# A change to a kernel

A Trainium2 kernel in raw Bass. Each change is traced through the code before it is run; then its result is given, and at the end why.

## The inputs

From the reference program:

~~~python
kernel_name = 'mk_flamingo_gated_d1_seqx_r4_5f485a'
~~~

The reference program's inputs, by name, type and shape:

~~~text
x: float32 [4, 512, 1024]
ctx_4096: float32 [4, 64, 1024]
g_xattn: float32 [1]
g_ffn: float32 [1]
L0_xattn_Wq: float32 [4096, 1024]
L0_xattn_Wk: float32 [1024, 1024]
L0_xattn_Wv: float32 [1024, 1024]
L0_xattn_Wd: float32 [1024, 4096]
L0_ffn_w_gate: float32 [512, 1024]
L0_ffn_s_wgate: float32 [512]
L0_ffn_w_up: float32 [512, 1024]
L0_ffn_s_wup: float32 [512]
L0_ffn_w_down: float32 [1024, 512]
L0_ffn_s_wdown: float32 [1024]
L0_ffn_inv_gate: float32 [1024]
L0_ffn_inv_up: float32 [1024]
L0_ffn_inv_inter: float32 [512]
~~~

## The kernel

This version passes the check below. Parts that the changes do not touch are left out, as marked.

~~~python
from contextlib import ExitStack
import numpy as np
import concourse.bass as bass
from concourse import mybir
F32 = mybir.dt.float32
F32R = mybir.dt.float32r
BF16 = mybir.dt.bfloat16
ACT = mybir.ActivationFunctionType
ALU = mybir.AluOpType
AX_X = mybir.AxisListType.X
P = 128
BATCH, SEQ, DIM = 4, 512, 1024
HEADS, KV_HEADS, HD, KEYS = 32, 8, 128, 64
FFN = 512
HALVES = 2
EC = DIM // P
FC = FFN // P
HTOK = BATCH * SEQ // HALVES
HTILES = HTOK // P
TILES = HALVES * HTILES
PTILES = SEQ // P
HKEYS = BATCH * KEYS // HALVES
PAIRS = HEADS // 2
GROUPS = KV_HEADS
HB = BATCH // HALVES
BT = SEQ // P
UPG = 2 * HB
UNITS = GROUPS * UPG
OPG = HB * 2 * BT
VPG = 8
WDS = 3
CH = 512
# ... lines 33 to 40 stand in the diff
QMAX = 127.0
LIMIT = 10.0
MASKED = -3.0e38
# ... lines 44 to 63 left out
def gated_block(nc, x, ctx_t, g_att, g_ffn, wq_t, wk_t, wv_t, wd_t, wg_t, wu_t, wo_t,
                s_gate, s_up, s_down, inv_gate, inv_up, inv_inter, consts, out):
    kv_dram = nc.dram_tensor("kv_scratch", (HALVES * GROUPS, P, 3, HKEYS), F32, kind="Internal").ap()
    x1_dram = nc.dram_tensor("x1_scratch", (TILES, P, DIM), F32, kind="Internal").ap()
    root = ExitStack()
    with root:
        def sem(name):
            return root.enter_context(nc.semaphore(name))
        def sb(stack, name, shape, dt):
            return stack.enter_context(nc.sbuf_tensor(name, [P] + shape, dt))
# ... lines 74 to 98 left out
        with ExitStack() as s:
# ... lines 100 to 110 left out
            wq_hi = sb(s, "wq_hi", [2, EC * 256], F32R)
# ... lines 112 to 114 left out
            wd_hi = sb(s, "wd_hi", [WDS, CH], F32R)
            with ExitStack() as over:
                wd_raw = sb(over, "wd_raw", [WDS, CH], F32)
            wd_lo = sb(s, "wd_lo", [WDS, CH], F32R)
            rot = sb(s, "rot", [2, 2, CH], F32)
            red = sb(s, "red", [3, 2 * BT], F32)
            xn = sb(s, "xn", [DIM], F32)
# ... lines 122 to 130 stand in the diff
            ib = sb(s, "ib", [2, FFN], BF16)
            qi = sb(s, "qi", [2, FC, P], BF16)
            xi = sb(s, "xi", [2, FFN], F32)
            sb(s, "gap_a", [TO_XT - FAR], F32)
            xa = sb(s, "xa", [2, DIM], F32)
# ... lines 136 to 146 stand in the diff
            v_sd = sb(s, "v_sd", [DIM], F32)
# ... lines 148 to 154 stand in the diff
        eps_set, gate_done = sem("eps_set"), sem("gate_done")
        ctx_hi_done = sem("ctx_hi_done")
        ctx_lo_done = [sem("ctx_lo_done0"), sem("ctx_lo_done1")]
# ... lines 158 to 164 left out
        norm2_done = sem("norm2_done")
        xt_ps, xt_hi_done, xt_lo_done = sem("xt_ps"), sem("xt_hi_done"), sem("xt_lo_done")
        wq_in = [sem(f"wq_in{k}") for k in range(2)]
        wd_in = [sem(f"wd_in{k}") for k in range(WDS)]
# ... lines 169 to 171 left out
        qa_done, q_done = sem("qa_done"), sem("q_done")
        ropea_done, ropeb_done, rope_done = sem("ropea_done"), sem("ropeb_done"), sem("rope_done")
        s_done, mask_done, max_done, sub_done, exp_done = sem("s_done"), sem("mask_done"), sem("max_done"), sem("sub_done"), sem("exp_done")
        sum_done, rcp_done, share_done, p_done = sem("sum_done"), sem("rcp_done"), sem("share_done"), sem("p_done")
        pt_ps, pt_hi_done, pt_lo_done = sem("pt_ps"), sem("pt_hi_done"), sem("pt_lo_done")
        vw_ps, vw_hi_done, vw_lo_done = sem("vw_ps"), sem("vw_hi_done"), sem("vw_lo_done")
# ... lines 178 to 184 stand in the diff
        amax_done, imax_done = sem("amax_done"), sem("imax_done")
        scale_done, inv_done, rg_done, ru_done = sem("scale_done"), sem("inv_done"), sem("rg_done"), sem("ru_done")
        tg_ps, tu_ps, qg_done, qu_done = sem("tg_ps"), sem("tu_ps"), sem("qg_done"), sem("qu_done")
# ... lines 188 to 193 left out
        Q_BANK, S_BANK, T_BANK, O_BANK, V_BANK = 0, 2, 3, 4, 6
# ... lines 195 to 208 left out
            if t < 3:
                return rot[:, t - 1, :, :].rearrange("p a n -> p (a n)")
            return far[:, 2 * (t - 3), :]
# ... lines 212 to 218 stand in the diff
            def load_ctx(c):
                rows = slice(c * EC // 2, (c + 1) * EC // 2)
                sp.dma_start(ctx[:, rows, :], ctx_t[:, rows, :]).then_inc(ctx_in[c], 16)
            load_ctx(0)
            for b in range(KVB):
# ... lines 224 to 232 left out
                if b == 1:
                    sp.dma_start(gates[:, 0:1], g_att.partition_broadcast(P)).then_inc(gate_in, 16)
                    sp.dma_start(gates[:, 1:2], g_ffn.partition_broadcast(P)).then_inc(gate_in, 16)
                sp.dma_start(acc[:, b, :], x[b, :, :]).then_inc(x_in[b], 16)
            def load_wq(pair):
                dst = wq_raw[:, pair % 2, :].rearrange("p (c j h d) -> p c j h d", j=2, h=2, d=64)
                src = wq_t[pair % PAIRS, :, :].rearrange("p (c h j d) -> p c h j d", h=2, j=2, d=64)
                for h in range(2):
                    for j in range(2):
                        sp.dma_start(dst[:, :, j, h, :], src[:, :, h, j, :]).then_inc(wq_in[pair % 2], 16)
            def load_wd(v):
                g, n, p, hd = (v // VPG) % GROUPS, (v % VPG) // 4, (v // 2) % 2, v % 2
                k = 2 * n + hd
                sp.dma_start(wd_raw[:, v % WDS, :], wd_t[2 * g + p, :, k * CH:(k + 1) * CH]).then_inc(wd_in[v % WDS], 16)
# ... lines 247 to 249 left out
            def store(part, src):
                for h in range(HALVES):
                    sp.dma_start(kv_dram[h * GROUPS:(h + 1) * GROUPS, :, part, :].rearrange("g p k -> p g k"),
                                 src[:, :, h * HKEYS:(h + 1) * HKEYS]).then_inc(kv_store, 16)
# ... lines 254 to 264 left out
            def load_k(gg):
                for r in range(2):
                    for j in range(2):
                        src = kv_dram[gg, j * 64:(j + 1) * 64, 0, :].rearrange("p (b k) -> p b k", b=HB)
                        dst = kblk[r * 64:(r + 1) * 64, j, 1:3, :] if r else kblk[0:64, j, 0:4:3, :]
                        sp.dma_start(dst, src).then_inc(k_in, 16)
# ... lines 271 to 278 left out
            def next_values(gg):
                if gg < HALVES * GROUPS:
                    sp.wait_ge(vw_ps, VPG * gg)
                    load_v(gg)
            def store_rows(half, t):
                sp.wait_ge(o_done, (half * GROUPS + GROUPS - 1) * OPG + (t // BT) * 2 * BT + BT + t % BT + 1)
                sp.dma_start(x1_dram[half * HTILES + t, :, :], acc[:, t, :]).then_inc(x1_store[t], 16)
            load_k(0)
            load_v(0)
            for half in range(HALVES):
                for u in range(UNITS):
                    unit, gg = half * UNITS + u, half * GROUPS + u // UPG
                    if u % 2 == 0 and unit // 2 + 1 < HALVES * PAIRS:
                        if unit >= 2:
                            sp.wait_ge(q_done, unit)
# ... lines 294 to 310 left out
                    if u == 3 and half == 1:
                        for t in range(HTILES):
                            sp.wait_ge(x1_store[t], 16)
                            sp.wait_ge(part_done, TILES + t + 1)
                            sp.dma_start(acc[:, t, :], x[HTILES + t, :, :]).then_inc(x_in[t], 16)
                if half == 0:
                    sp.wait_ge(part_done, TILES)
# ... lines 318 to 320 left out
                    sp.wait_ge(s_done, UNITS)
# ... lines 322 to 324 left out
                    next_values(GROUPS)
                    sp.wait_ge(xt_ps, HTILES + 1)
                    sp.dma_start(xn[:, :], x[TILES - 1, :, :]).then_inc(xl_in[HTILES - 1], 16)
                    sp.wait_ge(o_ps, GROUPS * OPG - 2 * BT)
                    for t in range(3, HTILES - 1):
                        sp.dma_start(rows_of(1, t), x[HTILES + t, :, :]).then_inc(xl_in[t], 16)
                    for t in range(HTILES):
# ... lines 332 to 345 stand in the diff
                sp.wait_ge(x1_store[n % HTILES], 16 * (n // HTILES + 1))
                sp.dma_start(xa[:, n % 2, :], x1_dram[n, :, :]).then_inc(xa_in[n % 2], 16)
            def load_sum(n):
                if there(n - 2):
                    sp.wait_ge(sum2_done, n - 1)
                sp.dma_start(xb[:, n % 2, :], x1_dram[n, :, :]).then_inc(xb_in[n % 2], 16)
# ... lines 352 to 363 stand in the diff
            for k in range(4):
                sp.wait_ge(out_store[k], 16 * (TILES // 4))
        @block.tensor
        def _(pe):
            def three(dst, a_hi, a_lo, b_hi, b_lo, start, stop):
                pe.matmul(dst, a_hi, b_hi, start=start, stop=False)
                pe.matmul(dst, a_hi, b_lo, start=False, stop=False)
# ... lines 371 to 398 left out
            def turn_rows(half, t):
# ... lines 400 to 402 left out
                if half == 1 and t == 0:
                    pe.wait_ge(ropeb_done, UNITS)
                if half == 1 and t == BT:
                    pe.wait_ge(o_done, GROUPS * OPG)
                if half == 1 and t == BT + 1:
                    pe.wait_ge(vw_lo_done, 2 * GROUPS * VPG)
# ... lines 409 to 411 left out
            def queries(unit, part):
                half, b, pair, slot = unit // UNITS, unit % 2, unit // 2, (unit // 2) % 2
                j, c = part // 4, part % 4
                if j == 0 and c == 0:
                    if unit % UNITS < 2:
                        pe.wait_ge(xt_lo_done, half * HTILES + (b + 1) * BT)
# ... lines 418 to 428 left out
                if c == 3:
                    ins.then_inc(q_done if j else qa_done, 1)
            def score(unit):
# ... lines 432 to 442 left out
            def turn_probs(unit):
                pe.wait_ge(p_done, unit + 1)
                if unit:
                    pe.wait_ge(pt_lo_done, unit)
                for t in range(BT):
                    ins = pe.transpose(p_turned[:, t * P:(t + 1) * P], prob[:, 2 * t:2 * t + 2, :].rearrange("p a b -> p (a b)"), ident)
                ins.then_inc(pt_ps, 1)
            def values(gg, i):
                v, hd = gg * VPG + i, i % 2
                if i == 0:
                    pe.wait_ge(v_in, 32 * (gg + 1))
                pe.wait_ge(wd_lo_done, v + 1)
                if v >= 2:
                    pe.wait_ge(vw_lo_done, 2 * (v - 1))
                keys = slice(hd * KEYS, hd * KEYS + HKEYS)
                three(bank(V_BANK + i % 2), v_t[:, 0, keys], v_t[:, 1, keys], wd_hi[:, v % WDS, :], wd_lo[:, v % WDS, :],
                      True, True).then_inc(vw_ps, 1)
            def outputs(gg, c):
# ... lines 461 to 467 left out
                cols, dst = slice(n * CH, (n + 1) * CH), bank(O_BANK + c % 2)
# ... lines 469 to 474 left out
            def slot(half, u):
# ... lines 476 to 548 left out
                if kind == 3:
# ... lines 550 to 557 left out
                    if filled:
                        outputs(gg - 1, 15)
                    turn_probs(unit - 2)
                    queries(unit, 3)
                    score(unit - 1)
                    queries(unit, 4)
                    values(gg, 4)
                    queries(unit, 5)
# ... lines 566 to 606 stand in the diff
                for ec in range(EC):
                    ins = pe.matmul(bank(4), qg[:, n % 2, ec, :], wg[:, ec, :], start=(ec == 0), stop=(ec == EC - 1))
                ins.then_inc(g_ps, 1)
            def up(n):
                if n == 0:
                    pe.wait_ge(fw_in[1], 16)
# ... lines 613 to 618 left out
            def down(n):
                if n == 0:
                    pe.wait_ge(fw_in[2], 16)
# ... lines 622 to 627 left out
            def turn_gate(n):
                pe.wait_ge(rg_done, n + 1)
                for ec in range(EC):
                    ins = pe.transpose(bank(0, 2)[:, ec * P:(ec + 1) * P], xg[:, n % 2, ec * P:(ec + 1) * P], ident)
                ins.then_inc(tg_ps, 1)
            def turn_up(n):
                pe.wait_ge(ru_done, n + 1)
                for ec in range(EC):
                    ins = pe.transpose(bank(2, 2)[:, ec * P:(ec + 1) * P], xu[:, n % 2, ec * P:(ec + 1) * P], ident)
                ins.then_inc(tu_ps, 1)
            def turn_inter(n):
                pe.wait_ge(ri_done, n + 1)
                if there(n - 1):
                    pe.wait_ge(r_done, n)
# ... lines 642 to 648 stand in the diff
                    gate(s - 1)
                    up(s - 1)
                if there(s):
                    turn_gate(s)
                if there(s - 2):
                    turn_inter(s - 2)
                if there(s):
                    turn_up(s)
        @block.scalar
        def _(act):
            def split_ctx(c):
                rows = slice(c * EC // 2, (c + 1) * EC // 2)
                act.wait_ge(ctx_in[c], 16)
                act.activation(ctx_hi[:, rows, :], ctx[:, rows, :], ACT.Copy).then_inc(ctx_hi_done, 1)
# ... lines 663 to 669 left out
            def split_wq(pair, k):
                cols = slice(k * CH, (k + 1) * CH)
                act.wait_ge(wq_in[pair % 2], 64 * (pair // 2 + 1))
                act.activation(wq_hi[:, pair % 2, cols], wq_raw[:, pair % 2, cols], ACT.Copy).then_inc(wq_hi_done, 1)
            def split_wd(v):
                if v < HALVES * GROUPS * VPG:
                    act.wait_ge(wd_in[v % WDS], 16 * (v // WDS + 1))
                    act.activation(wd_hi[:, v % WDS, :], wd_raw[:, v % WDS, :], ACT.Copy).then_inc(wd_hi_done, 1)
# ... lines 678 to 690 left out
            def root(n, half):
                act.wait_ge(stat_done, HTILES * n)
                act.activation(newton[:, 0, :], mv[:, half * HTILES:(half + 1) * HTILES, 1], ACT.Sqrt, bias=eps[:, 0:1]).then_inc(root_done, 1)
            root(1, 0)
            act.wait_ge(gate_in, 32)
            act.activation(gates[:, :], gates[:, :], ACT.Tanh).then_inc(gate_done, 1)
            def copy_rows(half, t):
                act.wait_ge(xt_ps, half * HTILES + t + 1)
                act.activation(xt_hi[:, :, t * P:(t + 1) * P],
                               turn_banks(half, t).rearrange("p (c n) -> p c n", c=EC), ACT.Copy).then_inc(xt_hi_done, 1)
            def copy_probs(unit):
                p, b, gg = (unit // HB) % 2, unit % HB, unit // UPG
                act.wait_ge(pt_ps, unit + 1)
                if gg >= 1:
                    act.wait_ge(o_ps, (gg - 1) * OPG + (b + 1) * 2 * BT)
                act.activation(pt_hi[:, p, b, :], p_turned, ACT.Copy).then_inc(pt_hi_done, 1)
            def copy_values(gg, i):
                n, p, hd = i // 4, (i // 2) % 2, i % 2
                act.wait_ge(vw_ps, gg * VPG + i + 1)
                if gg >= 1:
                    act.wait_ge(o_ps, (gg - 1) * OPG + (3 + n) * BT)
                cols = slice(n * CH, (n + 1) * CH)
                for bl in range(HB):
                    rows = slice(64 * ((hd + bl) % 2), 64 * ((hd + bl) % 2) + 64)
                    act.activation(vw_hi[rows, p, bl, cols], bank(V_BANK + i % 2)[rows, :], ACT.Copy).then_inc(vw_hi_done, 1)
            def exponential(unit):
                act.wait_ge(sub_done, unit + 1)
                act.activation(prob[:, :, :], prob[:, :, :], ACT.Exp, scale=SCALE).then_inc(exp_done, 1)
# ... lines 719 to 721 left out
            def slot(half, u):
# ... lines 723 to 754 left out
                if kind == 3:
# ... lines 756 to 761 left out
                    copy_probs(unit - 2)
                    next_wq(unit, 3)
                    split_wd(VPG * gg + 6)
                    exponential(unit - 1)
                    copy_values(gg, 4)
                    copy_values(gg, 5)
                if half == 0 and u == UNITS - 2:
# ... lines 769 to 797 stand in the diff
                    act.wait_ge(xg_done, n - 1)
                    act.wait_ge(xu_done, n - 1)
                if n == HTILES:
                    act.wait_ge(norm2_done, 2)
                act.activation(yb[:, n % 2, :], xa[:, n % 2, :], ACT.Identity, scale=rstd2[:, n:n + 1],
                               bias=shift2[:, n:n + 1]).then_inc(y_done, 1)
            def evacuate_gate(n):
                act.wait_ge(tg_ps, n + 1)
                act.activation(qg[:, n % 2, :, :].rearrange("p c n -> p (c n)"), bank(0, 2), ACT.Copy, bias=-MAGIC).then_inc(qg_done, 1)
            def evacuate_up(n):
                act.wait_ge(tu_ps, n + 1)
                act.activation(qu[:, n % 2, :, :].rearrange("p c n -> p (c n)"), bank(2, 2), ACT.Copy, bias=-MAGIC).then_inc(qu_done, 1)
# ... lines 810 to 812 left out
            def round_rows(n):
                act.wait_ge(inv_done, n + 1)
                act.activation(xg[:, n % 2, :], xg[:, n % 2, :], ACT.Copy, scale=sc[:, n % 2, 4:5], bias=MAGIC).then_inc(rg_done, 1)
                act.activation(xu[:, n % 2, :], xu[:, n % 2, :], ACT.Copy, scale=sc[:, n % 2, 5:6], bias=MAGIC).then_inc(ru_done, 1)
            def round_inter(n):
                act.wait_ge(iinv_done, n + 1)
                act.activation(xi[:, n % 2, :], xi[:, n % 2, :], ACT.Copy, scale=sc[:, n % 2, 7:8], bias=MAGIC).then_inc(ri_done, 1)
            def silu(n):
                act.wait_ge(go_done, n + 1)
# ... lines 822 to 830 stand in the diff
                    evacuate_gate(s - 1)
                    evacuate_up(s - 1)
                if there(s + 1):
                    rows(s + 1)
                if there(s):
                    round_rows(s)
                if there(s - 2):
# ... lines 838 to 843 stand in the diff
                pool.tensor_tensor(dst, full, hi.bitcast(F32), ALU.subtract).then_inc(done, 1)
            pool.wait_ge(ctx_hi_done, 2)
            lower(ctx_lo[:, EC // 2:, :], ctx[:, EC // 2:, :], ctx_hi[:, EC // 2:, :], ctx_lo_done[1])
            def split_wq(pair, k):
                cols = slice(k * CH, (k + 1) * CH)
                pool.wait_ge(wq_hi_done, 4 * pair + k + 1)
                lower(wq_lo[:, pair % 2, cols], wq_raw[:, pair % 2, cols], wq_hi[:, pair % 2, cols], wq_lo_done)
            def split_wd(v):
                if v < HALVES * GROUPS * VPG:
                    pool.wait_ge(wd_hi_done, v + 1)
                    lower(wd_lo[:, v % WDS, :], wd_raw[:, v % WDS, :], wd_hi[:, v % WDS, :], wd_lo_done)
# ... lines 855 to 857 left out
            def add_turned(unit):
                pool.wait_ge(ropeb_done, unit + 1)
                pool.tensor_tensor(rot[:, 0, :, :], rot[:, 0, :, :], rot[:, 1, :, :], ALU.add).then_inc(rope_done, 1)
            def slot(half, u):
# ... lines 862 to 870 left out
                if kind == 1:
# ... lines 872 to 874 left out
                    if unit > 1:
                        split_wd(VPG * gg + 1)
                        split_wd(VPG * gg + 2)
                if kind == 2:
# ... lines 879 to 884 stand in the diff
                    split_wd(VPG * gg + 4)
                    next_wq(unit, 2)
                    split_wd(VPG * gg + 5)
                    next_wq(unit, 3)
                    split_wd(VPG * gg + 6)
            for t in range(BT):
                split_wq(0, t)
                if t < WDS:
                    split_wd(t)
            for half in range(HALVES):
                for u in range(UNITS):
                    slot(half, u)
# ... lines 897 to 905 stand in the diff
                    pool.wait_ge(tu_ps, n - 1)
                pool.tensor_tensor(xu[:, n % 2, :], yb[:, n % 2, :], v_iu[:, :], ALU.mult).then_inc(xu_done, 1)
# ... lines 908 to 911 left out
            def scale_inter(n):
                pool.wait_ge(ib_done, n + 1)
                if there(n - 2):
                    pool.wait_ge(ti_ps, n - 1)
                pool.tensor_tensor(xi[:, n % 2, :], ib[:, n % 2, :], v_ii[:, :], ALU.mult).then_inc(xi_done, 1)
            def add_rows(n):
# ... lines 918 to 924 stand in the diff
                    scale_up(s)
                if there(s - 2):
# ... lines 927 to 929 left out
        def _(dve):
            dve.memset(eps[:, 0:1], EPS).then_inc(eps_set, 1)
            def lower(dst, full, hi, done):
                dve.tensor_tensor(dst, full, hi.bitcast(F32), ALU.subtract).then_inc(done, 1)
# ... lines 934 to 938 left out
            def kv_rows(m):
# ... lines 940 to 948 left out
                src, a, b = (v.rearrange("p (g d) -> p g d", g=2) for v in (bank(m % 2)[:, 0:KVC], kv_a[:, :], kv_b[:, :]))
                dve.tensor_tensor(a, src, kcos, ALU.mult).then_inc(small_done, 1)
                for d, e in ((slice(0, 64), slice(64, 128)), (slice(64, 128), slice(0, 64))):
                    dve.tensor_tensor(b[:, :, d], src[:, :, e], ksin[:, :, d], ALU.mult).then_inc(small_done, 1)
                small += 3
                dve.wait_ge(small_done, small)
                dve.tensor_tensor(kv_a[:, :], kv_a[:, :], kv_b[:, :], ALU.add).then_inc(kv_dve, 1)
# ... lines 956 to 965 left out
            def aggregate(half, parts):
                dve.wait_ge(part_done, parts)
                for t in range(half * HTILES, (half + 1) * HTILES):
                    dve.bn_aggr(mv[:, t, :], stat[:, 2 * t:2 * t + 2, :]).then_inc(stat_done, 1)
            def reciprocal_root(n, half, done):
# ... lines 971 to 976 left out
                dve.scalar_tensor_tensor(out=newton[:, 2, :], in0=mv[:, half * HTILES:(half + 1) * HTILES, 1], scalar=eps[:, 0:1],
                                         in1=newton[:, 2, :], op0=ALU.add, op1=ALU.mult).then_inc(small_done, 1)
                dve.wait_ge(small_done, small + 3)
                dve.tensor_scalar(newton[:, 2, :], newton[:, 2, :], -0.5, 1.5, ALU.mult, ALU.add).then_inc(small_done, 1)
# ... lines 981 to 984 left out
            def second_norm(n, half):
                reciprocal_root(n, half, rstd2)
                tiles = slice(half * HTILES, (half + 1) * HTILES)
                dve.scalar_tensor_tensor(out=shift2[:, tiles], in0=mv[:, tiles, 0], scalar=-1.0, in1=rstd2[:, tiles],
                                         op0=ALU.mult, op1=ALU.mult).then_inc(norm2_done, 1)
# ... lines 990 to 1008 left out
            def normalise(half, t):
                tile = half * HTILES + t
                if half == 0:
                    if t == HTILES - 1:
                        dve.wait_ge(xt_ps, 1)
                    src = acc[:, t, :]
                else:
                    dve.wait_ge(xl_in[t], 16)
                    src = rows_of(half, t)
                dve.tensor_scalar(rows_of(half, t), src, mv[:, tile, 0:1], rstd1[:, tile:tile + 1],
                                  ALU.subtract, ALU.mult).then_inc(xn_done, 1)
            def lower_rows(half, t):
                dve.wait_ge(xt_hi_done, half * HTILES + t + 1)
                lower(xt_lo[:, :, t * P:(t + 1) * P], turn_banks(half, t).rearrange("p (c n) -> p c n", c=EC),
                      xt_hi[:, :, t * P:(t + 1) * P], xt_lo_done)
# ... lines 1024 to 1029 left out
            def turn_second(unit):
                dve.wait_ge(q_done, unit + 1)
                if unit:
                    dve.wait_ge(rope_done, unit)
                dve.tensor_tensor(rot[:, 1, :, :], bank(Q_BANK + 1).unsqueeze(1).broadcast_to([P, 2, SEQ]),
                                  cst[:, C_ROPE:C_ROPE + 2 * SEQ].rearrange("p (a n) -> p a n", a=2), ALU.mult).then_inc(ropeb_done, 1)
            def softmax_a(unit):
# ... lines 1037 to 1048 left out
            def softmax_b(unit):
# ... lines 1050 to 1058 left out
            def lower_probs(unit):
                p, b = (unit // HB) % 2, unit % HB
                dve.wait_ge(pt_hi_done, unit + 1)
                lower(pt_lo[:, p, b, :], p_turned, pt_hi[:, p, b, :], pt_lo_done)
            def lower_values(gg, i):
                n, p, hd = i // 4, (i // 2) % 2, i % 2
                cols = slice(n * CH, (n + 1) * CH)
                for bl in range(HB):
                    rows = slice(64 * ((hd + bl) % 2), 64 * ((hd + bl) % 2) + 64)
                    dve.wait_ge(vw_hi_done, 2 * (gg * VPG + i) + bl + 1)
                    lower(vw_lo[rows, p, bl, cols], bank(V_BANK + i % 2)[rows, :], vw_hi[rows, p, bl, cols], vw_lo_done)
            def add(gg, c):
                b, n, t = c // (2 * BT), (c // BT) % 2, c % BT
                tile, cols = b * BT + t, slice(n * CH, (n + 1) * CH)
                dve.wait_ge(o_ps, gg * OPG + c + 1)
                if gg % GROUPS == 0 and n == 0:
                    dve.wait_ge(x_in[tile], 16 * (gg // GROUPS + 1))
                dve.tensor_tensor(acc[:, tile, cols], bank(O_BANK + c % 2), acc[:, tile, cols], ALU.add).then_inc(o_done, 1)
            def new_statistics(half, tiles):
                for t in tiles:
                    dve.wait_ge(o_done, (half * GROUPS + GROUPS - 1) * OPG + (t // BT) * 2 * BT + BT + t % BT + 1)
                    statistics(half * HTILES + t, acc[:, t, :])
            def slot(half, u):
# ... lines 1082 to 1150 left out
                if half == 0 and u == UNITS - 1:
                    reciprocal_root(2, 1, rstd1)
                if half == 1 and u == 1:
                    new_statistics(0, range(0, BT))
                if half == 1 and u == 2:
                    new_statistics(0, range(BT, HTILES))
# ... lines 1157 to 1213 stand in the diff
                dve.wait_ge(y_done, n + 1)
                if there(n - 2):
                    dve.wait_ge(tg_ps, n - 1)
                dve.tensor_tensor(xg[:, n % 2, :], yb[:, n % 2, :], v_ig[:, :], ALU.mult).then_inc(xg_done, 1)
# ... lines 1218 to 1222 left out
            def scales(n):
                k = n % 2
                dve.wait_ge(xu_done, n + 1)
                greatest(sc[:, k, 1:2], xu[:, k, :], amax_done)
                dve.wait_ge(amax_done, 2 * n + 2)
                dve.tensor_scalar(sc[:, k, 2:4], sc[:, k, 0:2], 1.0 / QMAX, 1e-8, ALU.mult, ALU.max).then_inc(scale_done, 1)
                dve.wait_ge(scale_done, n + 1)
                dve.reciprocal(sc[:, k, 4:6], sc[:, k, 2:4]).then_inc(inv_done, 1)
            def scale_of_inter(n):
                k = n % 2
                dve.wait_ge(imax_done, n + 1)
                dve.tensor_scalar(sc[:, k, 6:7], sc[:, k, 6:7], 1.0 / QMAX, 1e-8, ALU.mult, ALU.max).then_inc(iscale_done, 1)
                dve.wait_ge(iscale_done, n + 1)
                dve.reciprocal(sc[:, k, 7:8], sc[:, k, 6:7]).then_inc(iinv_done, 1)
                dve.tensor_tensor(gscale[:, k:k + 1], sc[:, k, 6:7], gates[:, 1:2], ALU.mult).then_inc(ogate_done, 1)
            def out_rows(n):
                dve.wait_ge(ogate_done, n + 1)
                if there(n - 4):
                    dve.wait_ge(out_store[n % 4], 16 * (n // 4))
                dve.wait_ge(dn_ps, n + 1)
                dve.scalar_tensor_tensor(out=result(n), in0=bank(6, 2), scalar=gscale[:, n % 2:n % 2 + 1], in1=v_sd[:, :],
                                         op0=ALU.mult, op1=ALU.mult).then_inc(r_done, 1)
# ... lines 1245 to 1251 stand in the diff
            def up_rows(n):
                k = n % 2
# ... lines 1254 to 1268 stand in the diff
                    greatest(sc[:, s % 2, 6:7], xi[:, s % 2, :], imax_done)
                if there(s - 3):
                    out_rows(s - 3)
                if there(s - 2):
                    scale_of_inter(s - 2)
# ... lines 1274 to 1279 stand in the diff
    from concourse.bass_utils import run_bass_kernel_spmd
    def rows(w, n):
        return np.ascontiguousarray(np.asarray(w).T.reshape(n, P, -1).transpose(1, 0, 2))
    a = {}
    a["x"] = np.ascontiguousarray(np.asarray(x).reshape(TILES, P, DIM))
    a["ctx_t"] = rows(np.asarray(ctx_4096).reshape(BATCH * KEYS, DIM), EC)
# ... lines 1286 to 1301 left out
~~~

## The check

Each version is built for the chip and then run in the instruction-level simulator with its race detector on. The run must end, and the outputs must be finite and agree with the reference within bounds. A version can fail by a data race, a semaphore race, a deadlock, NaN or inf, wrong values, a read of memory that it has not written, or a refusal by the build. The simulator fills memory that was never written with NaN and refuses most reads of bytes that still belong to an earlier tile.

## Change 1, to the kernel above

~~~diff
--- before.py
+++ after.py
@@ -33,8 +33,8 @@
 KVC = 256
 KVB = 2 * DIM // KVC
 TO_XT = 8 * CH + 8 * DIM + 4 * P + 2 * (HKEYS + KEYS) + CH
-FAR = 5 * DIM + 11 * FFN + FC * P
-NEAR = 7 * DIM + 18
+FAR = 6 * DIM + 10 * FFN
+NEAR = 14 * DIM + 3 * FFN + 24
 SCALE = floatSCALE = float(HD) ** -0.5
 EPS = 1e-5
 MAGIC = 12582912.0
@@ -122,9 +122,7 @@
             acc = sb(s, "acc", [HTILES, DIM], F32)
         with ExitStack() as s:
             xb = sb(s, "xb", [2, DIM], F32)
-            res = sb(s, "res", [2, DIM], F32)
-            qg = sb(s, "qg", [2, EC, P], BF16)
-            qu = sb(s, "qu", [2, EC, P], BF16)
+            res = sb(s, "res", [4, DIM], F32)
             go = sb(s, "go", [2, FFN], F32)
             uo = sb(s, "uo", [2, FFN], F32)
             sl = sb(s, "sl", [2, FFN], F32)
@@ -136,11 +134,10 @@
             yb = sb(s, "yb", [2, DIM], BF16)
             xg = sb(s, "xg", [2, DIM], F32)
             xu = sb(s, "xu", [2, DIM], F32)
+            qg = sb(s, "qg", [2, EC, P], BF16)
+            qu = sb(s, "qu", [2, EC, P], BF16)
             sc = sb(s, "sc", [2, 8], F32)
             gscale = sb(s, "gscale", [2], F32)
-            sb(s, "gap_b", [EC * HTOK - NEAR], F32)
-            wg = sb(s, "wg", [EC, FFN], BF16)
-            wu = sb(s, "wu", [EC, FFN], BF16)
             wo = sb(s, "wo", [FC, DIM], BF16)
             v_ig = sb(s, "v_ig", [DIM], F32)
             v_iu = sb(s, "v_iu", [DIM], F32)
@@ -148,7 +145,10 @@
             v_ii = sb(s, "v_ii", [FFN], F32)
             v_sg = sb(s, "v_sg", [FFN], F32)
             v_su = sb(s, "v_su", [FFN], F32)
-            res_far = sb(s, "res_far", [2, DIM], F32)
+            sb(s, "gap_b", [2 * EC * HTOK - NEAR], F32)
+            wg = sb(s, "wg", [EC, FFN], BF16)
+            sb(s, "gap_c", [EC * 256], F32)
+            wu = sb(s, "wu", [EC, FFN], BF16)
         cst_in, kcst_in, gate_in = sem("cst_in"), sem("kcst_in"), sem("gate_in")
         ctx_in = [sem("ctx_in0"), sem("ctx_in1")]
         kv_in = [sem("kv_in0"), sem("kv_in1")]
@@ -178,7 +178,7 @@
         o_ps, o_done = sem("o_ps"), sem("o_done")
         x1_store = [sem(f"x1_store{t}") for t in range(HTILES)]
         fw_in = [sem("fw_in0"), sem("fw_in1"), sem("fw_in2")]
-        fv_in, fs_in = sem("fv_in"), sem("fs_in")
+        fv_in, fs_in, fp_in = sem("fv_in"), sem("fs_in"), sem("fp_in")
         xa_in = [sem("xa_in0"), sem("xa_in1")]
         xb_in = [sem("xb_in0"), sem("xb_in1")]
         y_done, xg_done, xu_done = sem("y_done"), sem("xg_done"), sem("xu_done")
@@ -212,7 +212,7 @@
         def there(n):
             return 0 <= n < TILES
         def result(n):
-            return (res if n % 4 < 2 else res_far)[:, n % 2, :]
+            return res[:, n % 4, :]
         block = root.enter_context(nc.Block())
         @block.sync
         def _(sp):
@@ -332,14 +332,16 @@
                         store_rows(0, t)
             sp.wait_ge(q_done, HALVES * UNITS)
             sp.wait_ge(x1_store[0], 16)
+            sp.dma_start(xa[:, 0, :], x1_dram[0, :, :]).then_inc(xa_in[0], 16)
+            for dst, src in ((v_ig, inv_gate), (v_iu, inv_up)):
+                sp.dma_start(dst[:, :], src.partition_broadcast(P)).then_inc(fp_in, 16)
             sp.wait_ge(x1_store[1], 16)
-            for k in range(2):
-                sp.dma_start(xa[:, k, :], x1_dram[k, :, :]).then_inc(xa_in[k], 16)
-            for dst, src in ((v_ig, inv_gate), (v_iu, inv_up), (v_sd, s_down), (v_ii, inv_inter)):
-                sp.dma_start(dst[:, :], src.partition_broadcast(P)).then_inc(fv_in, 16)
+            sp.dma_start(xa[:, 1, :], x1_dram[1, :, :]).then_inc(xa_in[1], 16)
             for dst, src in ((v_sg, s_gate), (v_su, s_up)):
                 sp.dma_start(dst[:, :], src.partition_broadcast(P)).then_inc(fs_in, 16)
-            for t in range(HTILES):
+            for dst, src in ((v_ii, inv_inter), (v_sd, s_down)):
+                sp.dma_start(dst[:, :], src.partition_broadcast(P)).then_inc(fv_in, 16)
+            for t in range(BT):
                 store_rows(1, t)
             def load_rows(n):
                 sp.wait_ge(y_done, n - 1)
@@ -352,12 +354,16 @@
             def store_out(n):
                 sp.wait_ge(sum2_done, n + 1)
                 sp.dma_start(out[n, :, :], result(n)).then_inc(out_store[n % 4], 16)
-            for s in range(-1, TILES + 5):
+            load_rows(2)
+            load_rows(3)
+            for t in range(BT, HTILES):
+                store_rows(1, t)
+            for s in range(1, TILES + 5):
                 if there(s - 5):
                     store_out(s - 5)
                 if there(s - 3):
                     load_sum(s - 3)
-                if there(s + 3) and s + 3 >= 2:
+                if there(s + 3):
                     load_rows(s + 3)
             for k in range(2):
                 sp.wait_ge(xa_in[k], 16 * (TILES // 2))
@@ -566,41 +572,10 @@
                     queries(unit, 6)
                     values(gg, 5)
                     queries(unit, 7)
-            def last_outputs(half):
-                unit, gg = (half + 1) * UNITS, (half + 1) * GROUPS
-                turn_probs(unit - 2)
-                values(gg - 1, 6)
-                outputs(gg - 1, 0)
-                values(gg - 1, 7)
-                outputs(gg - 1, 1)
-                score(unit - 1)
-                outputs(gg - 1, 2)
-                if half == 0:
-                    turn_rows(1, 0)
-                for c in range(3, 6):
-                    outputs(gg - 1, c)
-                if half == 0:
-                    turn_rows(1, 1)
-                outputs(gg - 1, 6)
-                if half == 0:
-                    turn_rows(1, 2)
-                outputs(gg - 1, 7)
-                turn_probs(unit - 1)
-                for c in range(8, 13):
-                    outputs(gg - 1, c)
-                if half == 0:
-                    turn_rows(1, 3)
-                for c in range(13, 16):
-                    outputs(gg - 1, c)
-            for t in range(BT):
-                turn_rows(0, t)
-            for half in range(HALVES):
-                for u in range(UNITS):
-                    slot(half, u)
-                last_outputs(half)
             def gate(n):
                 if n == 0:
                     pe.wait_ge(fw_in[0], 16)
+                    pe.wait_ge(o_done, HALVES * GROUPS * OPG)
                 pe.wait_ge(qg_done, n + 1)
                 if there(n - 1):
                     pe.wait_ge(go_done, n)
@@ -642,7 +617,45 @@
                 for c in range(FC):
                     ins = pe.transpose(bank(6)[:, c * P:(c + 1) * P], xi[:, n % 2, c * P:(c + 1) * P], ident)
                 ins.then_inc(ti_ps, 1)
-            for s in range(TILES + 4):
+            def last_outputs(half):
+                unit, gg = (half + 1) * UNITS, (half + 1) * GROUPS
+                turn_probs(unit - 2)
+                values(gg - 1, 6)
+                outputs(gg - 1, 0)
+                values(gg - 1, 7)
+                outputs(gg - 1, 1)
+                score(unit - 1)
+                outputs(gg - 1, 2)
+                if half == 0:
+                    turn_rows(1, 0)
+                for c in range(3, 6):
+                    outputs(gg - 1, c)
+                if half == 0:
+                    turn_rows(1, 1)
+                outputs(gg - 1, 6)
+                if half == 0:
+                    turn_rows(1, 2)
+                outputs(gg - 1, 7)
+                turn_probs(unit - 1)
+                if half == 1:
+                    turn_gate(0)
+                for c in range(8, 11):
+                    outputs(gg - 1, c)
+                if half == 1:
+                    turn_up(0)
+                for c in range(11, 13):
+                    outputs(gg - 1, c)
+                if half == 0:
+                    turn_rows(1, 3)
+                for c in range(13, 16):
+                    outputs(gg - 1, c)
+            for t in range(BT):
+                turn_rows(0, t)
+            for half in range(HALVES):
+                for u in range(UNITS):
+                    slot(half, u)
+                last_outputs(half)
+            for s in range(1, TILES + 4):
                 if there(s - 3):
                     down(s - 3)
                 if there(s - 1):
@@ -769,29 +782,6 @@
                     root(2, 1)
                 if half == 1 and u == 3:
                     root(3, 0)
-            def last_outputs(half):
-                unit, gg = (half + 1) * UNITS, (half + 1) * GROUPS
-                copy_probs(unit - 2)
-                copy_values(gg - 1, 6)
-                split_wd(VPG * gg - 1)
-                copy_values(gg - 1, 7)
-                exponential(unit - 1)
-                if half == 0:
-                    for t in range(3):
-                        copy_rows(1, t)
-                copy_probs(unit - 1)
-                if half == 0:
-                    copy_rows(1, 3)
-            for t in range(BT):
-                copy_rows(0, t)
-                split_wq(0, t)
-                if t < WDS:
-                    split_wd(t)
-            for half in range(HALVES):
-                for u in range(UNITS):
-                    slot(half, u)
-                last_outputs(half)
-            act.wait_ge(norm2_done, 1)
             def rows(n):
                 act.wait_ge(xa_in[n % 2], 16 * (n // 2 + 1))
                 if there(n - 2):
@@ -822,9 +812,36 @@
                 if there(n - 2):
                     act.wait_ge(it_done, n - 1)
                 act.activation(sl[:, n % 2, :], go[:, n % 2, :], ACT.Silu).then_inc(sl_done, 1)
-            rows(0)
-            root(4, 1)
-            for s in range(TILES + 3):
+            def last_outputs(half):
+                unit, gg = (half + 1) * UNITS, (half + 1) * GROUPS
+                copy_probs(unit - 2)
+                copy_values(gg - 1, 6)
+                split_wd(VPG * gg - 1)
+                copy_values(gg - 1, 7)
+                if half == 1:
+                    act.wait_ge(norm2_done, 1)
+                    rows(0)
+                exponential(unit - 1)
+                if half == 1:
+                    rows(1)
+                if half == 0:
+                    for t in range(3):
+                        copy_rows(1, t)
+                if half == 1:
+                    round_rows(0)
+                copy_probs(unit - 1)
+                if half == 0:
+                    copy_rows(1, 3)
+            for t in range(BT):
+                copy_rows(0, t)
+                split_wq(0, t)
+                if t < WDS:
+                    split_wd(t)
+            for half in range(HALVES):
+                for u in range(UNITS):
+                    slot(half, u)
+                last_outputs(half)
+            for s in range(1, TILES + 3):
                 if there(s - 3):
                     evacuate_inter(s - 3)
                 if there(s - 1):
@@ -838,6 +855,8 @@
                     round_inter(s - 2)
                 if there(s - 1):
                     silu(s - 1)
+                if s == 3:
+                    root(4, 1)
         @block.gpsimd
         def _(pool):
             def lower(dst, full, hi, done):
@@ -879,6 +898,10 @@
                     add_turned(unit - 1)
                     next_wq(unit, 0)
                     next_wq(unit, 1)
+                    if half == 1 and u == UNITS - 2:
+                        pool.wait_ge(q_done, unit)
+                        pool.dma_start(wg[:, :, :].rearrange("p c n -> p (c n)"), wg_t).then_inc(fw_in[0], 16)
+                        pool.dma_start(wu[:, :, :].rearrange("p c n -> p (c n)"), wu_t).then_inc(fw_in[1], 16)
                 if kind == 3:
                     split_wd(VPG * gg + 3)
                     add_turned(unit - 1)
@@ -897,9 +920,8 @@
                 add_turned((half + 1) * UNITS - 1)
                 split_wd((half + 1) * GROUPS * VPG - 1)
             pool.wait_ge(q_done, HALVES * UNITS)
-            for k, (dst, src) in enumerate(((wg, wg_t), (wu, wu_t), (wo, wo_t))):
-                pool.dma_start(dst[:, :, :].rearrange("p c n -> p (c n)"), src).then_inc(fw_in[k], 16)
-            pool.wait_ge(fv_in, 16 * 4)
+            pool.dma_start(wo[:, :, :].rearrange("p c n -> p (c n)"), wo_t).then_inc(fw_in[2], 16)
+            pool.wait_ge(fp_in, 32)
             def scale_up(n):
                 pool.wait_ge(y_done, n + 1)
                 if there(n - 2):
@@ -918,7 +940,10 @@
                 pool.wait_ge(r_done, n + 1)
                 pool.wait_ge(xb_in[n % 2], 16 * (n // 2 + 1))
                 pool.tensor_tensor(result(n), result(n), xb[:, n % 2, :], ALU.add).then_inc(sum2_done, 1)
-            for s in range(TILES + 5):
+            scale_up(0)
+            scale_up(1)
+            pool.wait_ge(fv_in, 32)
+            for s in range(2, TILES + 5):
                 if there(s - 5):
                     add_rows(s - 5)
                 if there(s):
@@ -1157,57 +1182,6 @@
                     aggregate(0, TILES + HTILES)
                 if half == 1 and u == UPG + 1:
                     second_norm(3, 0)
-            def last_outputs(half):
-                unit, gg = (half + 1) * UNITS, (half + 1) * GROUPS
-                turn_second(unit - 1)
-                lower_probs(unit - 2)
-                lower_values(gg - 1, 6)
-                add(gg - 1, 0)
-                lower_values(gg - 1, 7)
-                add(gg - 1, 1)
-                if half == 0:
-                    normalise(1, 0)
-                softmax_a(unit - 1)
-                add(gg - 1, 2)
-                if half == 0:
-                    lower_rows(1, 0)
-                add(gg - 1, 3)
-                add(gg - 1, 4)
-                softmax_b(unit - 1)
-                if half == 0:
-                    normalise(1, 1)
-                add(gg - 1, 5)
-                if half == 0:
-                    normalise(1, 2)
-                    lower_rows(1, 1)
-                add(gg - 1, 6)
-                if half == 0:
-                    lower_rows(1, 2)
-                add(gg - 1, 7)
-                lower_probs(unit - 1)
-                for c in range(8, 13):
-                    add(gg - 1, c)
-                    if half == 0 and c == 11:
-                        normalise(1, 3)
-                    if half == 1 and c < 12:
-                        new_statistics(1, [c - 8])
-                if half == 0:
-                    lower_rows(1, 3)
-                for c in range(13, 16):
-                    add(gg - 1, c)
-            dve.wait_ge(gate_done, 1)
-            for t in range(BT):
-                normalise(0, t)
-            for t in range(BT):
-                lower_rows(0, t)
-            for half in range(HALVES):
-                for u in range(UNITS):
-                    slot(half, u)
-                last_outputs(half)
-            new_statistics(1, range(BT, HTILES))
-            aggregate(1, 2 * TILES)
-            second_norm(4, 1)
-            dve.wait_ge(fv_in, 16 * 4)
             def greatest(top, src, done):
                 dve.tensor_reduce(top, src, AX_X, ALU.max, apply_absolute_value=True).then_inc(done, 1)
             def scale_gate(n):
@@ -1245,7 +1219,7 @@
             def gate_rows(n):
                 k = n % 2
                 if n == 0:
-                    dve.wait_ge(fs_in, 16 * 2)
+                    dve.wait_ge(fs_in, 32)
                 dve.wait_ge(g_ps, n + 1)
                 dve.scalar_tensor_tensor(out=go[:, k, :], in0=bank(4), scalar=sc[:, k, 2:3], in1=v_sg[:, :],
                                          op0=ALU.mult, op1=ALU.mult).then_inc(go_done, 1)
@@ -1254,15 +1228,70 @@
                 dve.wait_ge(u_ps, n + 1)
                 dve.scalar_tensor_tensor(out=uo[:, k, :], in0=bank(5), scalar=sc[:, k, 3:4], in1=v_su[:, :],
                                          op0=ALU.mult, op1=ALU.mult).then_inc(uo_done, 1)
-            for s in range(TILES + 4):
-                if there(s):
-                    scale_gate(s)
-                if there(s):
-                    dve.wait_ge(xg_done, s + 1)
-                    greatest(sc[:, s % 2, 0:1], xg[:, s % 2, :], amax_done)
+            def front(n):
+                scale_gate(n)
+                dve.wait_ge(xg_done, n + 1)
+                greatest(sc[:, n % 2, 0:1], xg[:, n % 2, :], amax_done)
+            def last_outputs(half):
+                unit, gg = (half + 1) * UNITS, (half + 1) * GROUPS
+                turn_second(unit - 1)
+                lower_probs(unit - 2)
+                lower_values(gg - 1, 6)
+                add(gg - 1, 0)
+                lower_values(gg - 1, 7)
+                add(gg - 1, 1)
+                if half == 0:
+                    normalise(1, 0)
+                softmax_a(unit - 1)
+                add(gg - 1, 2)
+                if half == 0:
+                    lower_rows(1, 0)
+                add(gg - 1, 3)
+                add(gg - 1, 4)
+                softmax_b(unit - 1)
+                if half == 0:
+                    normalise(1, 1)
+                add(gg - 1, 5)
+                if half == 1:
+                    dve.wait_ge(fp_in, 32)
+                    front(0)
+                if half == 0:
+                    normalise(1, 2)
+                    lower_rows(1, 1)
+                add(gg - 1, 6)
+                if half == 0:
+                    lower_rows(1, 2)
+                if half == 1:
+                    scales(0)
+                add(gg - 1, 7)
+                lower_probs(unit - 1)
+                for c in range(8, 13):
+                    add(gg - 1, c)
+                    if half == 0 and c == 11:
+                        normalise(1, 3)
+                if half == 1:
+                    front(1)
+                if half == 0:
+                    lower_rows(1, 3)
+                for c in range(13, 16):
+                    add(gg - 1, c)
+                if half == 1:
+                    scales(1)
+            dve.wait_ge(gate_done, 1)
+            for t in range(BT):
+                normalise(0, t)
+            for t in range(BT):
+                lower_rows(0, t)
+            for half in range(HALVES):
+                for u in range(UNITS):
+                    slot(half, u)
+                last_outputs(half)
+            for s in range(1, TILES + 4):
+                if there(s) and s >= 2:
+                    front(s)
                 if there(s - 2):
                     limit(s - 2)
-                if there(s):
+                if there(s) and s >= 2:
                     scales(s)
                 if there(s - 2):
                     dve.wait_ge(xi_done, s - 1)
@@ -1274,6 +1303,12 @@
                 if there(s - 1):
                     gate_rows(s - 1)
                     up_rows(s - 1)
+                if s < 3:
+                    new_statistics(1, range((s - 1) * BT, s * BT))
+                if s == 2:
+                    aggregate(1, 2 * TILES)
+                if s == 4:
+                    second_norm(4, 1)
 def kernel(x, ctx_4096, g_xattn, g_ffn, L0_xattn_Wq, L0_xattn_Wk, L0_xattn_Wv, L0_xattn_Wd, L0_ffn_w_gate, L0_ffn_s_wgate,
            L0_ffn_w_up, L0_ffn_s_wup, L0_ffn_w_down, L0_ffn_s_wdown, L0_ffn_inv_gate, L0_ffn_inv_up, L0_ffn_inv_inter):
     import concourse.bacc as bacc
~~~

### Trace

1. Hunks in order.
- Constants: FAR and NEAR are recomputed.
- FFN layout: `res` grows to 4 rows, `res_far` goes, `qg`/`qu` move behind `xu`, and `wg` and `wu` move to the end behind `gap_b`, with a new `gap_c` between them.
- Semaphores: `fp_in` is new. `result` indexes `res[:, n % 4, :]`.
- sync: xa[0], then `v_ig`/`v_iu` on `fp_in`, xa[1], `fs_in`, `fv_in`; `load_rows(2)` and `(3)` come between two groups of `store_rows(1, t)`; the loop starts at s=1.
- tensor: `last_outputs` moves below the FFN functions and gains `turn_gate(0)` and `turn_up(0)` for half 1; `gate(0)` waits on `o_done`.
- scalar: `rows(0)`, `rows(1)`, `round_rows(0)` enter `last_outputs`; `root(4, 1)` moves to s=3.
- gpsimd: wg and wu are loaded in slot 62; `scale_up(0)` and `(1)` are hoisted; the `fv_in` wait moves.
- vector: `front` and `scales` for 0 and 1 enter `last_outputs`; the last statistics move to s=1, 2 and 4; the `fv_in` wait is removed.

2. Layout before `xa`. xb 2·DIM + res 4·DIM = 6·DIM. go, uo, sl make 6·FFN, ib 1, qi 1, xi 2, so 10·FFN. FAR is 6·DIM + 10·FFN, so `xa` still starts at TO_XT.

3. Layout after `xa`. xa 2, yb 1, xg 2, xu 2, qg 1, qu 1, wo 2, v_ig, v_iu, v_sd 3: 14·DIM. v_ii, v_sg, v_su: 3·FFN. sc and gscale are 16 + 2 words, yet NEAR has 24. Is this a miscount? Rounding the 8 bytes of gscale to 32 gives 16 + 8 = 24. With that rounding `gap_b` is 16384 − 15896 = 488 words and `wg` begins exactly at TO_XT + 2·EC·HTOK. Without it `wg` would begin 24 bytes early. The allocator's rounding is not printed, and the Trainium skill does not say; a small risk stays.

4. What lies under wg and wu? Lines 100 to 110 are left out, but the names and sizes fit xt_hi and xt_lo (8192 words each) followed by the printed `wq_hi` of 2 × 2048 words. wg (8·512 bf16 = 2048 words) then covers wq_hi slot 0, `gap_c` skips slot 1, and wu covers slot 0 of the next wq buffer. The unseen lines 112 to 114 decide which name that buffer has; it is slot 0 in either case.

5. Is slot 0 dead when wg loads? The branch runs at half 1, u=30, unit 62, after `pool.wait_ge(q_done, unit)`, so units 0 to 61 have finished. Units 62 and 63 are pair 31, slot 1; pair 30 was slot 0's last user. On sync, unit 62 would load pair 32, but `unit // 2 + 1 < HALVES * PAIRS` is 32 < 32, false. Pair 30's splits preceded its queries. The wait cannot stall by itself: the `add_turned(61)` just before it waits for `ropeb_done` 62, which `turn_second(61)` gives only after q_done 62. Closed.

6. Is the xt area dead when the other buffers are written? sync waits `q_done` 64 before the xa and vector loads; pool waits the same before wo. yb follows xa_in; xg and xu follow y_done and fp_in; qg and qu follow the transposes. Queries are the printed readers of xt, so this closes.

7. Is the low area (xb, res, go, uo, sl, ib, qi, xi), which lies under the attention operands, free? The first write there is go, after g_ps, and `gate(0)` now waits `o_done` ≥ 2·8·16 = 256. `load_sum(0)` has no wait of its own, but it follows `store_rows(1, 7)`, which waits 15·16 + 8 + 4 + 3 + 1 = 256. Closed. `acc` lies beyond the end of wu, so the late stores and statistics still read it intact.

8. PSUM. turn_gate(0) writes banks 0 and 1. Their last reader, `turn_second(63)`, precedes rope_done 64, the score of unit 63 and p_done 64, which `turn_probs(63)` awaits. turn_up(0) writes banks 2 and 3. Bank 2 is the score bank, read before p_done 64. Bank 3 holds p_turned, read by `copy_probs(63)` and `lower_probs(63)`. Is turn_up ordered after them? Outputs 8, 9 and 10 come first; they consume batch 1's probabilities. Their wait stands in left-out lines 461 to 467, but a second line also orders it: DVE runs `lower_probs(63)` before `add(gg - 1, 8)`, and output 10 reuses output 8's bank, so it must follow that add. Gate uses bank 4 after the last add; up uses bank 5 after gate. The Trainium skill's PSUM page makes any two engines on one bank and quadrant at once an error; no such pair is found.

9. Can half 1's `last_outputs` deadlock? ACT rows(0) needs norm2_done 1 (DVE u=5) and xa_in[0], which needs only q_done 64 and an old store. exponential(63) then needs softmax_a(63), ahead of DVE's `front(0)`. DVE after add 5: fp_in 32, y_done 1. After add 6: scales(0) needs xu_done 1; pool gives it after fp_in and y_done. inv_done 1 lets ACT do round_rows(0), then copy_probs(63). PE has issued outputs 6 and 7 and turn_probs(63) before turn_gate(0) waits rg_done 1. `lower_probs(63)` comes after add 7, whose output precedes turn_gate. front(1) needs y_done 2, given after exponential(63). scales(1) needs scale_up(1). No cycle.

10. sync order. `store_rows(1, 3)` waits 248, reached at add 7. load_rows(2) and (3) wait y_done 1 and 2, both from `last_outputs`. Then 256, then s=1 loads 4 (y_done 3, ACT s=1). Old s=−1 and s=0 loaded 2 and 3: the count is intact. load_rows(8) waits x1_store[0] at 32, given by store_rows(1, 0).

11. Skipped iterations. PE s=0 held only turn_gate(0) and turn_up(0); ACT s=0 held rows(1) and round_rows(0); pool s=0 and 1 held scale_up; DVE s=0 and 1 held front and scales. amax_done: front(0) 1, scales(0) 2, front(1) 3, scales(1) 4, as `2 * n + 2` needs.

12. Does DVE read `v_sd` without a wait, since its fv_in wait is gone? out_rows(0) runs at s=3. At s=2 DVE waits xi_done ≥ 1, and pool's `scale_inter(0)` comes after `pool.wait_ge(fv_in, 32)`. Two DMAs of 16 make 32, so the full count is met, as the Trainium skill's DMA page requires. Closed by that chain; v_ii is covered directly, v_ig and v_iu by fp_in 32, v_sg and v_su by fs_in 32.

13. Late statistics. s=1 and s=2 do four tiles each, so part_done reaches 32 = 2·TILES and stat_done 32 for `root(4, 1)` on ACT at s=3. DVE's second_norm at s=4 needs that root; ACT through s=3 needs only DVE work through s=3 (scale_of_inter(1), scales(3), gate_rows(2)). `rows(8)` at ACT s=7 waits norm2_done 2. Columns 8 to 15 of rstd2 are disjoint from those in use.

14. In-place round_rows(0) writes xg and xu after both maxima; `scale_gate(2)` waits tg_ps 1; `rows(2)` waits xg_done and xu_done 1 before reusing yb. `result` reuse keeps its out_store[n % 4] wait.

15. Weighing. No fault follows from the printed lines. The riskiest new access is wg and wu loaded over wq slot 0 while units 62 and 63 still run; `pool.wait_ge(q_done, unit)` with pair 31 in slot 1 closes it. The unseen order of lines 100 to 114 and the 24-word rounding are the remaining risk. The forecast is a pass.

Verdict before the run: it passes the check (chance of passing: 84 in 100).

### Result

The version passed the check. It also gave the right result on a Trainium2 chip.

## Why change 1 passed

A near version failed with a data race:

~~~text
RaceCondition: Single-core race (core 0)
WRITE(wg) without proper synchronization with prior op READ(wq_hi) which is PE instruction #6002, but this WRITE is only synchronized with PE instructions through #6000. The current op is SDMA packets on SWDGE queue 0 (qPoolDynamic) engines 0,1,2,3,4,5,6,7,8,9,10,11,12,13,14,15 (#0 on engine 0).
Prior Instruction I-8006 :  PE Matmult out=[dt.float32@psum_set:[[4096, 128], [1, 512]]] in=[dt.float32r@xt_lo_set:[[8192, 128], [1, 512]], dt.float32r@wq_hi_set+2048:[[4096, 128], [1, 128]]] start_tensor_calc=False stop_tensor_calc=False tile_size=(128, 128) tile_position=(0, 0) 
[cut]
~~~

From that version to this one:

~~~diff
--- before.py
+++ after.py
@@ -34,6 +34,6 @@
 KVB = 2 * DIM // KVC
 TO_XT = 8 * CH + 8 * DIM + 4 * P + 2 * (HKEYS + KEYS) + CH
-FAR = 6 * DIM + 9 * FFN
-NEAR = 14 * DIM + 3 * FFN + 18
+FAR = 6 * DIM + 10 * FFN
+NEAR = 14 * DIM + 3 * FFN + 24
 SCALE = floatSCALE = float(HD) ** -0.5
 EPS = 1e-5
@@ -576,4 +576,5 @@
                 if n == 0:
                     pe.wait_ge(fw_in[0], 16)
+                    pe.wait_ge(o_done, HALVES * GROUPS * OPG)
                 pe.wait_ge(qg_done, n + 1)
                 if there(n - 1):
~~~

The change holds most narrowly where `wg` lands on `wq_hi` while units 62 and 63 still read slot 1. Two things keep it right: `pool.wait_ge(q_done, unit)` with unit 62, which retires pair 30 in slot 0, and the constants that put `wg` exactly on slot 0.

The near version had `9 * FFN` in FAR. The buffers before `xa` sum to 6·DIM + 10·FFN, so its `gap_a` was 512 words too long. NEAR's 18 lengthened `gap_b` by 6 words more. So `wg` started about 518 words or slightly more into slot 0 and ended as far inside slot 1. The message names that pair: WRITE(`wg`) against a PE read at `wq_hi_set+2048`, the first word of slot 1, synchronized only through #6000 while the reader is #6002. Waiting for unit 61 is enough only if `wg` stays inside slot 0. The rule comes from the code's layout and the message.

The near version also lacked the `o_done` wait in `gate(0)`. Without it, the printed lines do not order the matmul into bank 4 after the last vector add that reads that bank. That is likely a second fault; it was not run separately. The passing version has the wait.

The trace in hindsight. Step 6 names only the queries as readers of xt, but the printed `lower_rows` also reads `xt_hi`; the queries wait for its `xt_lo_done`, so `q_done` 64 covers it too. Steps 2, 3 and 5 decided it. Recounted: 6·DIM + 10·FFN is 11264 words, and 14·DIM + 3·FFN + 24 is 15896, leaving `gap_b` 488 words. The doubt in step 3 is likely settled: starting 24 bytes early, `wg` would touch the words before slot 0, and the message shows `xt_lo` still being read beside slot 1. Step 4 guessed the order of the left-out buffers; the message confirms that `wg` meets `wq_hi` but not the name of the buffer under `wu`. Step 8 rested partly on the left-out wait in `outputs`.

To carry over. When a buffer is loaded early over one slot of a ring still in use, add up every buffer and gap before it, allocator padding included, and check both ends against the slot that the wait retires.
